# A change to a kernel

A Trainium2 kernel in raw Bass. Each change is traced through the code before it is run; then its result is given, and at the end why.

## The inputs

From the reference program:

~~~python
kernel_name = 'mk_recurrent_d2_jaxref_r8_fd8f37'
~~~

The reference program's inputs, by name, type and shape:

~~~text
L0_attn_x: float32 [4, 512, 512]
L0_attn_wq: float32 [512, 512]
L0_attn_wk: float32 [512, 128]
L0_attn_wv: float32 [512, 128]
L0_attn_wo: float32 [512, 512]
L0_ffn_W_gate: float32 [512, 8]
L0_ffn_b_gate: float32 [8]
L0_ffn_W_e: float32 [8, 512, 512]
L0_ffn_b_e: float32 [8, 512]
L1_attn_Lambda_ri: float32 [64, 2]
L1_attn_p_ri: float32 [64, 2]
L1_attn_q_ri: float32 [64, 2]
L1_attn_Vc_ri: float32 [64, 64, 2]
L1_attn_Ct_ri: float32 [1, 64, 2]
L1_attn_Bp: float32 [64, 1]
L1_attn_D: float32 [1]
L1_attn_log_step: float32 [1]
L1_ffn_weight: float32 [512, 512]
L1_ffn_weight_scale_inv: float32 [4, 4]
L1_ffn_bias: float32 [512]
~~~

## The kernel

This version passes the check below. Parts that the changes do not touch are left out, as marked.

~~~python
from contextlib import ExitStack
import numpy as np
import concourse.bass as bass
from concourse import mybir
from concourse.alu_op_type import AluOpType as ALU
ACT = mybir.ActivationFunctionType
AX = mybir.AxisListType
F32 = mybir.dt.float32
BF16 = mybir.dt.bfloat16
U32 = mybir.dt.uint32
F32R = mybir.dt.float32r
I32 = mybir.dt.int32
P = 128
NB, S, D = 4, 512, 512
KB = D // P
TPB = S // P
NT = NB * TPB
H, HD, KV = 32, 16, 8
R = H // KV
E, TOPK = 8, 2
NS = 64
MT = NT * TOPK + E
MPB = MT // NB
EPS = 1e-5
# ... lines 25 to 31 left out
for _name, _n in (("ident", P), ("mask", P), ("tri", P), ("cos", TPB * 8), ("sin", TPB * 8), ("s4", 16),
                  ("lower", E * E), ("i128", NT), ("i128m", MT + 1), ("tile", MT), ("iota", P), ("tilenum", TOPK * NT), ("part", 1), ("half", 1), ("eps", 1), ("minus", 1), ("sel", E)):
# ... lines 34 to 36 left out
def constants():
# ... lines 38 to 52 left out
    put("i128", P * np.arange(NT)[None, :])
# ... lines 54 to 56 left out
    put("tilenum", np.arange(TOPK * NT)[None, :] % NT)
    put("part", p)
    put("half", -0.5)
    put("eps", EPS)
    put("minus", -1.0)
# ... lines 62 to 65 left out
def due(n):
    return not isinstance(n, int) or n > 0
def nth(b, u):
    return b * (TPB // 2) + u // 2 + 1
# ... lines 70 to 73 left out
class Steps:
    def __init__(self):
        self.base, self.k, self.loop, self.per, self.start = 0, 0, None, 0, 0
    def one(self):
        self.k += 1
        return 1
    def count(self):
        n = self.base + self.k
        assert n > 0
        return n if self.loop is None else (self.loop - self.start) * self.per + n
    def enter(self, loop, per, start=1):
        self.close()
        self.loop, self.per, self.start = loop, per, start
    def leave(self, start, end):
        assert self.k == self.per, (self.k, self.per)
        self.base += self.per * (end - start)
        self.loop, self.k = None, 0
    def close(self):
        self.base += self.k
        self.k = 0
def build(nc, x_d, wq_d, wk_d, wv_d, wo_d, wg_d, bg_d, we_d, be_d, lam_d, p_d, q_d, vct_d, ct_d, bp_d, dd_d,
          step_d, wft_d, sc_d, bf_d, const_d, dft_d, out_d):
    ctx = ExitStack()
    with ctx:
# ... lines 98 to 103 left out
        def sems(name, n):
            return [sem(f"{name}{i}") for i in range(n)]
        xn_d = nc.dram_tensor("xn_rows", [NT * P, D], F32).ap()
# ... lines 107 to 113 left out
        def const(name):
            return cst[:, COLS[name][0]:COLS[name][1]]
        ident = const("ident")
# ... lines 117 to 128 left out
        s_tok = q_tok
# ... lines 130 to 134 left out
        number_b = sb("number_b", [P, TOPK * NT], BF16)
        d_c = sb("d_c", [P, 1])[:, :]
        roots = sb("roots", [P, 2, KB])
        slots = sb("slots", [P, TOPK, NT], U32)
# ... lines 139 to 167 left out
        a_x = sems("a_x", TPB)
        a_stat = sems("a_stat", 2)
        a_rstd = sems("a_rstd", 2)
        a_xn = sems("a_xn", 2)
        a_store = sems("a_store", TPB)
        a_tr = sems("a_tr", 2)
        a_xt = sems("a_xt", 2)
        a_xl = sems("a_xl", 2)
        a_high, a_low = sem("a_high"), sem("a_low")
        a_q = sems("a_q", 2)
        a_kvg = sems("a_kvg", 2)
        a_rope = sems("a_rope", 2)
        a_add = sems("a_add", 2)
        dve_steps, pool_steps = sem("dve_steps"), sem("pool_steps")
# ... lines 182 to 195 left out
        shift = take([P, TPB, 1])
        bgb = take([P, E])
        logit = take([P, NT, E])
# ... lines 199 to 223 left out
        first, second, tot, scan_a, scan_b, pos = (take([P, NT, E], restart=None if n else RB_AT) for n in range(6))
        chosen_b = take([P, NT, E], BF16)
        tiles_of, end_a, end_b = (take([P, E]) for _ in range(3))
        slot_f = take([P, TOPK, NT])
        slot_q = take([P, TOPK, NT])
        slot_p = take([P, TOPK, NT], BF16)
        eid_f = take([P, MT])
        compared = arena[:, RB_AT + 2 * NT * E:RB_AT + 2 * NT * E + MT * E]
        reached = take([P, TOPK * NT, MT + 2], BF16)[:, :, 0:MT + 1]
        of_tile = take([P, TOPK * NT, 2, MT], BF16)
        of_place = take([P, TOPK * NT, P], BF16)
# ... lines 235 to 244 left out
        def sp_a(e):
# ... lines 246 to 257 left out
            def store_and_load(b, more):
                for u in range(TPB):
                    e.wait_ge(a_xn[u % 2], nth(b, u))
# ... lines 261 to 264 left out
            with e.Fori(1, NB - 1) as b:
                store_and_load(b, True)
            store_and_load(NB - 1, False)
        def dve_a(e, st):
            v = nc.vector
            e.wait_ge(a_load, 32)
            def prepare(b, u):
                if (b, u) == (0, 2):
                    e.wait_ge(s4_load, 128)
                    v.tensor_scalar(bp_w[0:NS, :], ident[0:NS, :], 0.0, bp_c[0:NS, :], ALU.mult, ALU.add).then_inc(s4_bw, 1)
                if (b, u) == (0, 1):
                    v.tensor_copy(ident_b[:, :], ident).then_inc(dve_steps, st.one())
                    v.tensor_copy(mask_b[:, :], const("mask")).then_inc(dve_steps, st.one())
                    v.tensor_copy(tri_b[:, :], const("tri")).then_inc(dve_steps, st.one())
                    v.memset(ones_b[:, :], 1.0).then_inc(dve_steps, st.one())
                    v.memset(be3[:, :], 0.0).then_inc(dve_steps, st.one())
                if (b, u) == (0, 3):
                    v.tensor_copy(iota_b[:, :], const("iota")).then_inc(dve_steps, st.one())
                    v.tensor_copy(number_b[:, :], const("tilenum")).then_inc(dve_steps, st.one())
                if (b, u) == (0, 2):
                    v.tensor_copy(sel_e[:, :, :], const("sel").unsqueeze(2).to_broadcast([P, E, P])).then_inc(dve_steps, st.one())
# ... lines 286 to 292 left out
            def bias_parts(parts):
                e.wait_ge(be_load, 48)
                e.wait_ge(dve_steps, st.count())
                for part in parts:
                    rows = slice(32 * part, 32 * part + E)
                    for cut in range(part + 1):
                        v.tensor_copy(be3[rows, :], be_f[rows, :]).then_inc(dve_steps, st.one())
                        e.wait_ge(dve_steps, st.count())
                        if cut < part:
                            v.tensor_tensor(be_f[rows, :], be_f[rows, :], be3[rows, :], ALU.subtract).then_inc(dve_steps, st.one())
                            e.wait_ge(dve_steps, st.count())
            def numerators(c):
# ... lines 305 to 311 left out
                v.tensor_tensor(num[:, c], num[:, c], num_t, ALU.add if c == 0 else ALU.subtract).then_inc(dve_steps, st.one())
                e.wait_ge(dve_steps, st.count())
            def ranks(b, piece):
                shape = [P, TPB, E, E]
                if piece == 0:
                    for u in (2, 3):
                        e.wait_ge(a_rope[u % 2], nth(b, u))
# ... lines 319 to 323 left out
                if piece == 1:
                    e.wait_ge(dve_steps, st.count())
                    lower = const("lower").rearrange("p (e j) -> p e j", e=E).unsqueeze(1).to_broadcast(shape)
                    v.tensor_tensor(equal, equal, lower, ALU.mult).then_inc(dve_steps, st.one())
                    e.wait_ge(dve_steps, st.count())
                    v.tensor_tensor(above, above, equal, ALU.add).then_inc(dve_steps, st.one())
                if piece == 2:
                    e.wait_ge(dve_steps, st.count())
                    v.tensor_reduce(rank, above, AX.X, ALU.add).then_inc(dve_steps, st.one())
                if piece == 3:
# ... lines 334 to 338 left out
                    v.tensor_tensor(chosen_b[:, bass.ts(b, TPB), :], f, s, ALU.add).then_inc(r_chosen, 1)
# ... lines 340 to 342 left out
            def moments(b, u):
                e.wait_ge(dve_steps, st.count())
                alone(e)
                v.bn_aggr(mv[:, u, :], stats[:, u, 0:6]).then_inc(a_stat[u % 2], 1)
# ... lines 347 to 351 left out
            def low(b, u):
                e.wait_ge(a_xt[u % 2], nth(b, u))
                if due(at := nth(b, u) - 1):
# ... lines 355 to 357 left out
            def rope(b, u):
                if due(at := 4 * (nth(b, u) - 1)):
                    e.wait_ge(a_add[u % 2], at)
                for name, w, off, heads, src in (("q", D, 0, H, ps_q), ("k", KV * HD, D, KV, ps_kvg)):
                    e.wait_ge((a_q if name == "q" else a_kvg)[u % 2], nth(b, u))
                    x4 = src[u % 2][:, 0:w].rearrange("p (h d c) -> p h c d", h=heads, c=2)
                    for i, table in enumerate(("cos", "sin")):
                        o4 = rt[:, u % 2, i, off:off + w].rearrange("p (h c d) -> p h c d", h=heads, c=2)
                        tab = const(table)[:, u * 8:u * 8 + 8].unsqueeze(1).unsqueeze(1)
# ... lines 367 to 369 left out
                v.tensor_tensor(logit[:, b * TPB + u, :], ps_kvg[u % 2][:, 2 * KV * HD:KVG], bgb, ALU.add)\
                    .then_inc(a_rope[u % 2], 1)
            def ahead(b, u, more, n, stage):
                if u + n < TPB or more:
                    stage(b + (u + n) // TPB, (u + n) % TPB)
            def sequence(b, more):
                for u in range(TPB):
                    ahead(b, u, more, 3, statistics)
                    ahead(b, u, more, 1, low)
                    ahead(b, u, more, 3, moments)
# ... lines 380 to 398 left out
            st.close()
            sequence(0, True)
            st.close()
            with e.Fori(1, NB - 1) as b:
                st.enter(b, TPB * (1 + 4 + 1) + 7)
                sequence(b, True)
            st.leave(1, NB - 1)
# ... lines 406 to 409 left out
            st.close()
# ... lines 411 to 417 left out
        def dve_s4(e, st, b, h):
# ... lines 419 to 424 left out
            tab = const("s4").rearrange("p (c k) -> p c k", c=4)
            if h == 0:
# ... lines 427 to 434 left out
                v.tensor_scalar(den_r, lam_r, col[:, 4:5], col[:, 0:1], ALU.mult, ALU.add).then_inc(dve_steps, st.one())
                v.tensor_scalar(den_a, lam_i, col[:, 3:4], None, ALU.mult).then_inc(dve_steps, st.one())
                v.tensor_scalar(den_i, lam_r, col[:, 5:6], col[:, 1:2], ALU.mult, ALU.add).then_inc(dve_steps, st.one())
                v.tensor_scalar(den_b, lam_i, col[:, 4:5], None, ALU.mult).then_inc(dve_steps, st.one())
                e.wait_ge(dve_steps, st.count())
                tt(den_r, den_r, den_a, ALU.add)
                tt(den_i, den_i, den_b, ALU.add)
            if h == 1:
                tt(den_a, den_r, den_r, ALU.mult)
                tt(den_b, den_i, den_i, ALU.mult)
                tt(den_a, den_a, den_b, ALU.add)
# ... lines 446 to 452 left out
            for c, x, y, op in ((0, n_r, n_i, ALU.add), (1, n_i, n_r, ALU.subtract)):
# ... lines 454 to 456 left out
                if h == 3 + 2 * c:
                    tt(big[2], big[0], big[1], op)
                    v.tensor_reduce(part_sum[:, c], big[2], AX.X, ALU.add).then_inc(dve_steps, st.one())
# ... lines 460 to 475 left out
            tt(hx[:, 1], hx[:, 1], hx[:, 2], ALU.add)
            y_r, y_i, x_r, x_i = hx[:, 0, :, 0], hx[:, 1, :, 0], hx[:, 0, :, 1], hx[:, 1, :, 1]
            v.tensor_scalar(x_r, x_r, 1.0, None, ALU.add).then_inc(dve_steps, st.one())
# ... lines 479 to 481 left out
            tt(sq, sq, w_r, ALU.add)
# ... lines 483 to 485 left out
            for w, a, b, op in ((w_r, y_r, y_i, ALU.add), (w_i, y_i, y_r, ALU.subtract)):
# ... lines 487 to 491 left out
            for c, x, y, op in ((0, w_r, w_i, ALU.subtract), (1, w_i, w_r, ALU.add)):
# ... lines 493 to 497 left out
        def dve_taps(e, st):
# ... lines 499 to 503 left out
            v.tensor_tensor(taps[:, P:P + 1], taps[:, P:P + 1], d_c, ALU.add).then_inc(s4_row, 1)
            st.close()
# ... lines 506 to 528 left out
        def pool_a(e, st):
            g = nc.gpsimd
            e.wait_ge(a_load, 32)
            def inverse_root(b, u):
                e.wait_ge(a_stat[u % 2], nth(b, u))
                g.tensor_tensor(rstd[:, u, :], mv[:, u, 1:2], const("eps"), ALU.add).then_inc(pool_steps, st.one())
                g.tensor_tensor(shift[:, u, :], mv[:, u, 0:1], const("minus"), ALU.mult).then_inc(pool_steps, st.one())
                e.wait_ge(pool_steps, st.count())
                g.tensor_tensor(rstd[:, u, :], rstd[:, u, :], const("half"), ALU.pow).then_inc(pool_steps, st.one())
                e.wait_ge(pool_steps, st.count())
                g.tensor_tensor(shift[:, u, :], shift[:, u, :], rstd[:, u, :], ALU.mult).then_inc(a_rstd[u % 2], 1)
            def constant_columns():
                for par in range(2):
                    e.wait_ge(a_xn[par], NT // 2)
                g.memset(kstk[:, :, 112:P], 1.0).then_inc(pool_steps, st.one())
                g.memset(mstk, 0.0).then_inc(pool_steps, st.one())
                g.memset(qstk[:, :, :, 112:P], 0.0).then_inc(pool_steps, st.one())
                g.memset(vb[:, :, :, HD:HD + 1], 1.0).then_inc(pool_steps, st.one())
                e.wait_ge(pool_steps, st.count())
                g.memset(vb[:, :, :, HD + 1:], 0.0).then_inc(b_init, 1)
            def add(b, u):
                e.wait_ge(a_rope[u % 2], nth(b, u))
                alone(e)
                for w, off, heads, dst in ((D, 0, H, q_tok), (KV * HD, D, KV, k_tok)):
                    xc, xs = (rt[:, u % 2, i, off:off + w].rearrange("p (h c d) -> p h c d", h=heads, c=2) for i in (0, 1))
                    o = dst[:, b, u, :].rearrange("p (h c d) -> p h c d", h=heads, c=2)
                    for c, op in ((0, ALU.subtract), (1, ALU.add)):
                        i = g.tensor_tensor(o[:, :, c, :], xc[:, :, c, :], xs[:, :, 1 - c, :], op)
                        i.then_inc(a_add[u % 2], 1)
            def sequence(b, more):
                for u in range(TPB):
                    if u + 3 < TPB or more:
                        inverse_root(b + (u + 3) // TPB, (u + 3) % TPB)
                    if isinstance(b, int) and b == NB - 1 and u == 2:
                        constant_columns()
                    add(b, u)
            for u in range(3):
                inverse_root(0, u)
            st.close()
            sequence(0, True)
            st.close()
            with e.Fori(1, NB - 1) as b:
                st.enter(b, 3 * TPB)
                sequence(b, True)
            st.leave(1, NB - 1)
            sequence(NB - 1, False)
            st.close()
        def act_a(e):
            def normalise(b, u):
                e.wait_ge(a_rstd[u % 2], nth(b, u))
                if due(at := nth(b, u) - 1):
# ... lines 580 to 582 left out
                elif due(at := b * 16):
                    e.wait_ge(a_store[u + 2], at)
                nc.scalar.activation(xn[:, u % 2, :], xin[:, u, :], ACT.Identity, bias=shift[:, u, :], scale=rstd[:, u, :])\
# ... lines 586 to 589 left out
            def lift(b, u):
                e.wait_ge(a_tr[u % 2], nth(b, u))
                if due(at := nth(b, u) - 1):
# ... lines 593 to 617 left out
            with e.Fori(1, NB - 1) as b:
                sequence(b, True)
            sequence(NB - 1, False)
            for par in range(2):
                e.wait_ge(a_kvg[par], NT // 2)
            for x in range(E - E // NB, E):
                e.dma_start(w_e[:, x], we_d[x].rearrange("(k p) n -> p k n", p=P)).then_inc(e_load, 16)
        def pe_a(e):
            t = nc.tensor
            e.wait_ge(a_load, 32)
            def turn(b, u):
                e.wait_ge(a_xn[u % 2], nth(b, u))
                if due(at := nth(b, u) - 1):
# ... lines 631 to 634 left out
            def sequence(b, more):
                for u in range(TPB):
                    if u + 1 < TPB or more:
                        turn(b + (u + 1) // TPB, (u + 1) % TPB)
                    e.wait_ge(a_xl[u % 2], nth(b, u))
                    if due(at := nth(b, u) - 1):
# ... lines 641 to 653 left out
            with e.Fori(1, NB - 1) as b:
                sequence(b, True)
            sequence(NB - 1, False)
        def dve_route(e, st, h):
# ... lines 658 to 661 left out
            def running(a, spare, last, n):
                step = 1
                while step < n:
                    o = last if 2 * step >= n else spare
                    v.tensor_copy(o[:, 0:step], a[:, 0:step]).then_inc(dve_steps, st.one())
                    tt(o[:, step:], a[:, step:], a[:, 0:n - step], ALU.add)
                    a, spare, step = o, a, 2 * step
                return a
            if h < 0:
# ... lines 671 to 675 left out
                incl = running(tot, scan_a, scan_b, NT)
                tt(pos, pos, incl, ALU.add)
                n_e = incl[:, NT - 1, :]
                cmp = compared[:, 0:E * NT].rearrange("p (e i) -> p e i", e=E)
                tt(cmp, n_e.unsqueeze(2).to_broadcast([P, E, NT]), const("i128").unsqueeze(1).to_broadcast([P, E, NT]), ALU.is_gt)
                v.tensor_reduce(end_b, cmp, AX.X, ALU.add).then_inc(dve_steps, st.one())
# ... lines 682 to 688 left out
                tt(pos, pos, end_b.unsqueeze(1).to_broadcast([P, NT, E]), ALU.add)
            if h == 0:
                for k, pick in enumerate((first, second)):
                    tt(pick, pick, pos, ALU.mult)
                    v.tensor_reduce(slot_f[:, k, :], pick, AX.X, ALU.add).then_inc(dve_steps, st.one())
                    e.wait_ge(dve_steps, st.count())
                v.tensor_copy(slots[:, :, :], slot_f).then_inc(dve_steps, st.one())
                shape = [P, TOPK * NT, MT + 1]
                flat = slot_f.rearrange("p k n -> p (k n)")
                tt(reached, flat.unsqueeze(2).to_broadcast(shape), const("i128m").unsqueeze(1).to_broadcast(shape), ALU.is_ge)
                place = slot_q.rearrange("p k n -> p (k n)")
                v.tensor_reduce(place, reached, AX.X, ALU.add).then_inc(dve_steps, st.one())
                e.wait_ge(dve_steps, st.count())
                v.tensor_scalar(place, place, -1.0, float(-P), ALU.add, ALU.mult).then_inc(dve_steps, st.one())
                e.wait_ge(dve_steps, st.count())
                v.tensor_tensor(slot_p.rearrange("p k n -> p (k n)"), place, flat, ALU.add).then_inc(r_slots, 1)
                e.wait_ge(r_slots, 1)
            if h == 1:
                place = slot_p.rearrange("p k n -> p (k n)").unsqueeze(2).to_broadcast([P, TOPK * NT, P])
                v.tensor_tensor(of_place, place, iota_b[:, :].unsqueeze(1).to_broadcast([P, TOPK * NT, P]), ALU.is_equal)\
                    .then_inc(r_place, 1)
                shape = [P, TOPK * NT, MT]
# ... lines 711 to 713 left out
                v.tensor_scalar(of_tile[:, :, 0, :], of_tile[:, :, 0, :], const("part"), None, ALU.mult).then_inc(r_tile, 1)
                cmp = compared.rearrange("p (i e) -> p i e", e=E)
                tt(cmp, end_a.unsqueeze(1).to_broadcast([P, MT, E]), const("tile").unsqueeze(2).to_broadcast([P, MT, E]), ALU.is_le)
                v.tensor_reduce(eid_f, cmp, AX.X, ALU.add).then_inc(dve_steps, st.one())
# ... lines 718 to 721 left out
        def dve_tokens(e, st):
# ... lines 723 to 726 left out
            v.tensor_tensor(eid_f, eid_f, bank[7][:, 0:MT], ALU.add).then_inc(dve_steps, st.one())
# ... lines 728 to 735 left out
        def pe_back(e):
# ... lines 737 to 739 left out
            for n in range(TOPK * NT):
                i = t.matmul(bank[7][:, 0:2 * MT], of_place[:, n, :], of_tile[:, n].rearrange("p c i -> p (c i)"),
                             start=(n == 0), stop=(n == TOPK * NT - 1))
# ... lines 743 to 784 left out
        m_x, m_st = sems("m_x", 2), sems("m_st", 2)
# ... lines 786 to 807 left out
        def phase_a_over(e):
            for u in range(TPB):
                e.wait_ge(a_add[u % 2], 4 * NT // 2)
                e.wait_ge(a_store[u], 16 * NB)
        def pool_b(e, st):
# ... lines 813 to 820 left out
            def k_parts(b, h):
                if due(at := nth_of(NTU, b, h, 0)):
                    e.wait_ge(b_tq, at)
                e.wait_ge(pool_steps, st.count())
# ... lines 825 to 829 left out
                g.tensor_copy(twice(0, 32), k.unsqueeze(2).to_broadcast(shape)).then_inc(pool_steps, st.one())
                g.tensor_copy(kstk[:, :, 96:112], k).then_inc(pool_steps, st.one())
                e.wait_ge(pool_steps, st.count())
                alone(e)
                g.tensor_tensor(krest, k, kstk[:, :, 0:HD], ALU.subtract).then_inc(pool_steps, st.one())
                e.wait_ge(pool_steps, st.count())
                alone(e)
                g.tensor_copy(twice(32, 64), krest.unsqueeze(2).to_broadcast(shape)).then_inc(pool_steps, st.one())
                e.wait_ge(pool_steps, st.count())
# ... lines 839 to 858 left out
            def go(b, more):
                for h in range(NG):
                    if h == 0:
                        values(b)
                    if h + 2 < NG or more:
                        k_parts(*next_group(b, h, 2))
                    select(b, h)
                    if not due(b) and h == 1:
                        e.wait_ge(r_tokens, 1)
                        gather(0, 0)
                        gather(0, 1)
                    for m in tiles_at(b, h):
                        if m is not None and (m + 2 < MPB or more):
                            gather(b + (m + 2) // MPB, (m + 2) % MPB)
            k_parts(0, 0)
            k_parts(0, 1)
            go(0, True)
            st.close()
            with e.Fori(1, NB - 1) as b:
                st.enter(b, 4 * NG)
                go(b, True)
            st.leave(1, NB - 1)
            go(NB - 1, False)
            st.close()
# ... lines 883 to 907 left out
        def dve_b(e, st):
# ... lines 909 to 931 left out
            def normalise(b, h):
# ... lines 933 to 938 left out
                half = o2[:, :, (h % 2) * R * HD:(h % 2 + 1) * R * HD].rearrange("p t (r d) -> p t r d", r=R)
                v.tensor_tensor(half, o4[:, :, :, 0:HD], rsum.unsqueeze(3).to_broadcast([P, TPB, R, HD]), ALU.mult)\
                    .then_inc(b_on, 1)
            def go(b, more):
                for h in range(NG):
                    for n in range(NJ):
                        if h + 1 < NG or more:
                            maxima(*next_group(b, h, 1), n)
                        if n == 0 and h > 0:
                            normalise(b, h - 1)
                        if n == 0 and h == 0 and due(b):
                            normalise(b - 1, NG - 1)
                        if 2 <= n < 8 and (h + 2 < NG or more):
                            q_parts(e, st, *next_group(b, h, 2), n - 2)
                    if h + 1 < NG or more:
                        maxima_parts(*next_group(b, h, 1))
                    dve_s4(e, st, b, h)
                    if not due(b) and h < 2:
                        dve_route(e, st, h)
                    if h + 1 < NG or more:
                        maxima_rows(*next_group(b, h, 1))
                    if not due(b) and h == 1:
                        dve_tokens(e, st)
# ... lines 962 to 969 left out
            st.close()
            go(0, True)
            st.close()
            with e.Fori(1, NB - 1) as b:
                st.enter(b, NG * (6 + 3 + 1) + 9 + 6 + 2 * 4 + 1)
                go(b, True)
            st.leave(1, NB - 1)
            go(NB - 1, False)
# ... lines 978 to 980 left out
            st.close()
        def projected(e, b, u, from_bank=7):
            e.wait_ge(b_p, b * TPB + (u + 1))
            e.wait_ge(b_q, nth_of(1, b, NG, 0))
            nc.scalar.copy(s_tok[:, b, u, :], bank[from_bank][:, :]).then_inc(b_s, 1)
        def act_b(e):
# ... lines 987 to 1026 left out
            def go(b, more):
                for h in range(NG):
                    first, second = tiles_at(b, h)
                    late = h >= TPB and second is None
                    for n in range(NJ):
                        exps(b, h, n)
                        if n == TURN_AT and first is not None:
                            expert_x(b, first)
                    if not late and first is not None:
                        expert_y(b, first)
                    if h == 0 and due(b):
                        pair_out(b - 1, NG // 2 - 1)
                    if h % 2 == 0 and h:
                        pair_out(b, h // 2 - 1)
                    if second is not None:
                        expert_x(b, second)
                    if h + 2 < NG or more:
                        for i in range(NTU):
                            turned(*next_group(b, h, 2), i)
                    output(b, h)
                    if late and first is not None:
                        expert_y(b, first)
                    if h < TPB and due(b):
                        projected(e, b - 1, h)
                    if h == TPB:
                        first_pair(b)
                    if second is not None:
                        expert_y(b, second)
# ... lines 1055 to 1057 left out
            go(0, True)
            with e.Fori(1, NB - 1) as b:
                go(b, True)
            go(NB - 1, False)
# ... lines 1062 to 1065 left out
        def pe_b(e):
            t = nc.tensor
            for par in range(2):
                e.wait_ge(a_rope[par], NT // 2)
            e.wait_ge(b_init, 1)
            def turn(b, h, i):
# ... lines 1072 to 1077 left out
                elif h == 1 and not due(b):
                    e.wait_ge(b_te, NTU)
                elif due(at := nth_of(NMU, b, h, -NMU)):
# ... lines 1081 to 1187 left out
            def go(b, more):
                for h in range(NG):
# ... lines 1190 to 1211 left out
                    for n in range(NJ):
                        if h + 1 < NG or more:
                            scores_1(*next_group(b, h, 1), n)
                        scores_2(b, h, n)
                        if first is None:
                            continue
                        if n == TURN_AT:
                            expert(b, h, first, 0)
                        elif n in (LATE_AT if late else QUARTERS_AT):
                            expert(b, h, first, (LATE_AT if late else QUARTERS_AT).index(n) + 1)
                    if h == 0 and due(b):
                        turn_pair(b - 1, NG // 2 - 1, first_tiles_by(b, h))
                    if h % 2 == 0 and h:
                        turn_pair(b, h // 2 - 1, first_tiles_by(b, h))
                    if second is not None:
                        expert(b, h, second, 0)
                    transposes(0)
                    values(b, h, 0)
                    filler(0)
                    transposes(1)
                    values(b, h, 1)
                    values(b, h, 2)
                    transposes(2)
                    filler(1)
                    values(b, h, 3)
                    maxima(0)
                    filler(2)
                    maxima(1)
                    filler(3)
                    turn_out(b, h)
            for h in range(2):
                for i in range(NTU):
                    turn(0, h, i)
                if h == 0:
                    pe_route(e)
            for n in range(NJ):
                scores_1(0, 0, n)
            for i in range(NMU):
                turn_maxima(0, 0, i, False)
            go(0, True)
            with e.Fori(1, NB - 1) as b:
                go(b, True)
            go(NB - 1, False)
            turn_pair(NB - 1, NG // 2 - 1, NB * MPB)
            for u in range(TPB):
                for k in range(KB):
                    if u == 0 and k == 0:
                        e.wait_ge(s4_row, 1)
                    project(NB - 1, u, k, NB * MPB, 7 - u % 2)
        def sp_b(e):
            for u in range(TPB):
                e.wait_ge(a_kvg[u % 2], NT // 2)
            e.dma_start(wo, wo_d.rearrange("(k p) n -> p k n", p=P)).then_inc(b_wo, 16)
            def go(b):
                for m in range(MPB):
                    e.wait_ge(m_ye, b * MPB + (m + 1))
                    e.dma_start(y_t[b * MPB + m], yo[:, m % 2, :]).then_inc(m_st[m % 2], 16)
            go(0)
            with e.Fori(1, NB) as b:
                go(b)
        w_lin, c_x, c_g_o = w_e[:, 0], w_e[:, 1], w_e[:, 7]
        c_y = w_e[:, 2:4].rearrange("p e (t k) d -> p (e t) k d", k=TOPK)
        dft = w_e[:, 4:6]
        c_xn = w_e[:, 6, 0:2]
        c_g, c_o = c_g_o[:, 0:2], c_g_o[:, 2:4]
        c_xh = parts("c_xh", [P, 2, KB, P], "arena", 0)
        c_xl = parts("c_xl", [P, 2, KB, P], "arena", 2 * D)
        w_high = parts("w_high", [P, KB, D], "arena", OT_END)
        w_low = parts("w_low", [P, KB, D], "w_e", 0)
        toep_high = parts("toep_high", [P, D], "arena", OT_END + KB * D)
        toep_low = parts("toep_low", [P, D], "toep", 0)
        c_st = take([P, TPB, 8])
        c_mv = take([P, TPB, 2])
        c_rstd = take([P, TPB, 1])
        c_shift = take([P, TPB, 1])
        c_bias = take([P, D])
        c_scale = take([P, KB, KB])
        c_slot = take([P, TPB, TOPK, 1], U32)
        taps = take([P, P + D])
        c_dft = sem("c_dft")
        c_w, c_ws, c_ts = sem("c_w"), sem("c_ws"), sem("c_ts")
# ... lines 1293 to 1299 stand in the diff
        def gate(e, b, u):
            e.wait_ge(c_z[u % 2], nth(b, u))
            nc.scalar.activation(c_y[:, u, 1, :], c_y[:, u, 0, :], ACT.Silu, scale=1.0 / TOPK).then_inc(c_gate[u % 2], 1)
        def sp_c(e):
            e.wait_ge(m_y, NB * MPB)
            e.dma_start(dft, dft_d.rearrange("c (k p) n -> p c k n", p=P)).then_inc(c_dft, 16)
            e.dma_start(w_lin, wft_d.rearrange("(k p) n -> p k n", p=P)).then_inc(c_w, 16)
            e.dma_start(c_bias, bf_d.partition_broadcast(P)).then_inc(c_w, 16)
            e.dma_start(c_scale, sc_d.partition_broadcast(P)).then_inc(c_w, 16)
            for u in range(TPB):
                e.dma_start(c_x[:, u, :], x_t[u]).then_inc(c_ld[u], 16)
            sp_taps(e)
            def store(b, u):
                e.wait_ge(c_done[u % 2], nth(b, u))
                e.dma_start(out_t[b * TPB + u], c_o[:, u % 2, :]).then_inc(c_out[u], 16)
            def go(b, more):
                for u in range(TPB):
                    if more:
                        e.wait_ge(c_x1[u % 2], nth(b, u))
                        e.dma_start(c_x[:, u, :], x_t[(b + 1) * TPB + u]).then_inc(c_ld[u], 16)
                    if u >= 2:
                        store(b, u - 2)
                    elif due(b):
                        store(b - 1, u + 2)
            go(0, True)
            with e.Fori(1, NB - 1) as b:
                go(b, True)
            go(NB - 1, False)
            for u in (2, 3):
                store(NB - 1, u)
            for u in range(TPB):
                e.wait_ge(c_out[u], 16 * NB)
        def pool_c(e, st):
            g = nc.gpsimd
            e.wait_ge(m_y, NB * MPB)
            for par in range(2):
                e.wait_ge(m_st[par], 16 * NB * MPB // 2)
            def rows(b, u):
                if due(at := 32 * b):
                    e.wait_ge(c_ga[u], at)
                alone(e)
                g.tensor_copy(c_slot[:, u], slots[:, :, bass.ds(b * TPB + u, 1)]).then_inc(c_idx, 1)
                e.wait_ge(c_idx, b * TPB + u + 1)
                if due(at := nth(b, u) - 2):
                    e.wait_ge(c_x1[u % 2], at)
                alone(e)
# ... lines 1346 to 1387 stand in the diff
            w4 = w_lin.rearrange("p k (o c) -> p k o c", o=KB)
            sc4 = c_scale.rearrange("p o k -> p k o").unsqueeze(3)
            for k in range(KB):
                i = v.tensor_tensor(w4[:, k], w4[:, k], sc4[:, k].to_broadcast([P, KB, P]), ALU.mult)
                i.then_inc(c_ws, 1)
            for par in range(2):
                e.wait_ge(m_st[par], 16 * NB * MPB // 2)
            for k in range(KB):
                e.wait_ge(c_ws, k + 1)
                v.tensor_copy(w_high[:, k], w_lin[:, k]).then_inc(c_ws, 1)
            for k in range(KB):
                e.wait_ge(c_ws, KB + k + 1)
# ... lines 1400 to 1408 stand in the diff
            def layer_in(b, u):
                e.wait_ge(c_ld[u], b * 16 + 16)
                e.wait_ge(dve_steps, st.count())
                v.tensor_tensor(s_tok[:, b, u, :], s_tok[:, b, u, :], c_x[:, u, :], ALU.add).then_inc(c_x1[u % 2], 1)
            def statistics(b, u):
                e.wait_ge(c_x1[u % 2], nth(b, u))
                alone(e)
                v.bn_stats(c_st[:, u, 0:6], s_tok[:, b, u, :]).then_inc(dve_steps, st.one())
# ... lines 1417 to 1423 stand in the diff
                    e.wait_ge(c_conv[u % 2], at)
                v.tensor_tensor(c_xl[:, u % 2].rearrange("p k t -> p (k t)"), bank[u % 2][:, :],
                                c_xh[:, u % 2].rearrange("p k t -> p (k t)").bitcast(F32), ALU.subtract).then_inc(c_lo[u % 2], 1)
            def bias(b, u):
                e.wait_ge(c_lin[u % 2], nth(b, u))
                if due(at := nth(b, u) - 1):
                    e.wait_ge(c_prod[u % 2], at)
                v.tensor_tensor(c_g[:, u % 2, :], bank[2 + u % 2][:, :], c_bias, ALU.add).then_inc(c_pre[u % 2], 1)
            def product(b, u):
                e.wait_ge(c_conv[u % 2], nth(b, u))
                e.wait_ge(c_sil[u % 2], nth(b, u))
                if u >= 2:
                    e.wait_ge(c_out[u - 2], 16 * b + 16)
                elif due(at := 16 * b):
                    e.wait_ge(c_out[u + 2], at)
                v.tensor_tensor(c_o[:, u % 2, :], bank[4 + u % 2][:, :], c_g[:, u % 2, :], ALU.mult).then_inc(c_prod[u % 2], 1)
            def go(b, more):
                for u in range(TPB):
                    ahead = (b + (u + 3) // TPB, (u + 3) % TPB) if u + 3 < TPB or more else None
                    if ahead:
                        gated(*ahead)
                    if u + 1 < TPB or more:
                        low(b + (u + 1) // TPB, (u + 1) % TPB)
                    if ahead:
                        layer_in(*ahead)
# ... lines 1449 to 1467 stand in the diff
            v.tensor_tensor(toep_low[:, :], toep[:, :], toep_high[:, :].bitcast(F32), ALU.subtract).then_inc(c_ts, 1)
            e.wait_ge(b_s, NB * TPB)
            low(0, 0)
            st.close()
# ... lines 1472 to 1481 stand in the diff
            def go(b, more):
                for u in range(TPB):
                    if u + 1 < TPB or more:
                        lift(b + (u + 1) // TPB, (u + 1) % TPB)
                    if u + 2 < TPB or more:
                        norm(b + (u + 2) // TPB, (u + 2) % TPB)
                    e.wait_ge(c_pre[u % 2], nth(b, u))
                    a.activation(c_g[:, u % 2, :], c_g[:, u % 2, :], ACT.Silu).then_inc(c_sil[u % 2], 1)
                    if more:
                        gate(e, b + 1, u)
            def norm(b, u):
                e.wait_ge(c_r[u % 2], nth(b, u))
                if due(at := nth(b, u) - 1):
                    e.wait_ge(c_tr[u % 2], at)
                a.activation(c_xn[:, u % 2, :], s_tok[:, b, u, :], ACT.Identity, bias=c_shift[:, u, :], scale=c_rstd[:, u, :])\
                    .then_inc(c_n[u % 2], 1)
            def lift(b, u):
                e.wait_ge(c_tr[u % 2], nth(b, u))
                if due(at := nth(b, u) - 1):
                    e.wait_ge(c_conv[u % 2], at)
                a.copy(c_xh[:, u % 2].rearrange("p k t -> p (k t)"), bank[u % 2][:, :]).then_inc(c_te[u % 2], 1)
            norm(0, 0)
            norm(0, 1)
            lift(0, 0)
            go(0, True)
            with e.Fori(1, NB - 1) as b:
                go(b, True)
            go(NB - 1, False)
        def pe_c(e):
            t = nc.tensor
            e.wait_ge(c_ws, 3 * KB)
            e.wait_ge(c_ts, 1)
            e.wait_ge(b_m, NB * NG * NJ)
            e.wait_ge(b_e, NB * NG * NJ)
            def turn(b, u):
                e.wait_ge(c_n[u % 2], nth(b, u))
                if due(at := nth(b, u) - 1):
                    e.wait_ge(c_lo[u % 2], at)
                for k in range(KB):
                    i = t.transpose(bank[u % 2][:, k * P:(k + 1) * P], c_xn[:, u % 2, k * P:(k + 1) * P], ident)
                i.then_inc(c_tr[u % 2], 1)
            def work(b, u):
                e.wait_ge(c_lo[u % 2], nth(b, u))
                if due(at := nth(b, u) - 1):
                    e.wait_ge(c_prod[u % 2], at)
                passes = [(c_xh, 0), (c_xh, 1), (c_xl, 0)]
                for k in range(KB):
                    for n, (x, part) in enumerate(passes):
                        i = t.matmul(bank[2 + u % 2][:, :], x[:, u % 2, k, :], (w_high, w_low)[part][:, k, :],
                                     start=(k + n == 0), stop=(k + n == KB + 1))
                i.then_inc(c_lin[u % 2], 1)
                for k in range(KB):
                    for n, (x, part) in enumerate(passes):
                        i = t.matmul(bank[4 + u % 2][:, k * P:], x[:, u % 2, k, :],
                                     (toep_high, toep_low)[part][:, 0:D - k * P],
                                     start=(k + n == 0), stop=(k + n == KB + 1), skip_group_check=True)
                i.then_inc(c_conv[u % 2], 1)
            def go(b, more):
                for u in range(TPB):
                    if u + 1 < TPB or more:
                        turn(b + (u + 1) // TPB, (u + 1) % TPB)
                    work(b, u)
            turn(0, 0)
            go(0, True)
            with e.Fori(1, NB - 1) as b:
                go(b, True)
            go(NB - 1, False)
        @block.sync
        def _(e):
            sp_a(e)
            sp_b(e)
            sp_c(e)
        @block.vector
        def _(e):
            st = Steps()
            dve_a(e, st)
            dve_b(e, st)
            dve_c(e, st)
        @block.gpsimd
        def _(e):
# ... lines 1562 to 1591 left out
~~~

## The check

Each version is built for the chip and then run in the instruction-level simulator with its race detector on. The run must end, and the outputs must be finite and agree with the reference within bounds. A version can fail by a data race, a semaphore race, a deadlock, NaN or inf, wrong values, a read of memory that it has not written, or a refusal by the build. The simulator fills memory that was never written with NaN and refuses most reads of bytes that still belong to an earlier tile.

## Change 1, to the kernel above

~~~diff
--- before.py
+++ after.py
@@ -1293,7 +1293,7 @@
         c_lo = sems("c_lo", 2)
         c_ld, c_ga = sems("c_ld", TPB), sems("c_ga", TPB)
         c_idx = sem("c_idx")
-        c_z, c_gate, c_x1, c_stat, c_r, c_n = (sems(n, 2) for n in ("c_z", "c_gate", "c_x1", "c_stat", "c_r", "c_n"))
+        c_z, c_gate, c_x1, c_stat, c_root, c_r, c_n = (sems(n, 2) for n in ("c_z", "c_gate", "c_x1", "c_stat", "c_root", "c_r", "c_n"))
         c_tr, c_te, c_lin, c_conv, c_pre, c_sil, c_prod, c_done = (
             sems(n, 2) for n in ("c_tr", "c_te", "c_lin", "c_conv", "c_pre", "c_sil", "c_prod", "c_done"))
         c_out = sems("c_out", TPB)
@@ -1346,42 +1346,28 @@
                 for k in range(TOPK):
                     e.indirect_dma_start(c_y[:, u, k, :], None, y_d, bass.IndirectOffsetOnAxis(ap=c_slot[:, u, k, :], axis=0))\
                      .then_inc(c_ga[u], 16)
-            def root(b, u):
+            def inverse_root(b, u):
                 e.wait_ge(c_stat[u % 2], nth(b, u))
-                g.tensor_tensor(c_rstd[:, u, :], c_mv[:, u, 1:2], const("eps"), ALU.add).then_inc(pool_steps, st.one())
-                g.tensor_tensor(c_shift[:, u, :], c_mv[:, u, 0:1], const("minus"), ALU.mult).then_inc(pool_steps, st.one())
-                e.wait_ge(pool_steps, st.count())
-                g.tensor_tensor(c_rstd[:, u, :], c_rstd[:, u, :], const("half"), ALU.pow).then_inc(pool_steps, st.one())
-                e.wait_ge(pool_steps, st.count())
-                g.tensor_tensor(c_shift[:, u, :], c_shift[:, u, :], c_rstd[:, u, :], ALU.mult).then_inc(c_r[u % 2], 1)
-            def total(b, u):
-                e.wait_ge(c_prod[u % 2], nth(b, u))
+                g.tensor_tensor(c_rstd[:, u, :], c_mv[:, u, 1:2], const("half"), ALU.pow).then_inc(c_root[u % 2], 1)
+            def experts(b, u):
+                e.wait_ge(c_ga[u], b * 32 + 32)
                 alone(e)
-                g.tensor_tensor(c_o[:, u % 2, :], c_o[:, u % 2, :], s_tok[:, b, u, :], ALU.add).then_inc(c_done[u % 2], 1)
-            def go(b, more):
-                for u in range(TPB):
-                    if u + 1 < TPB or more:
-                        root(b + (u + 1) // TPB, (u + 1) % TPB)
-                    if more:
-                        rows(b + 1, u)
-                    if u >= 2:
-                        total(b, u - 2)
-                    elif due(b):
-                        total(b - 1, u + 2)
+                g.tensor_tensor(c_y[:, u, 0, :], c_y[:, u, 0, :], c_y[:, u, 1, :], ALU.add).then_inc(c_z[u % 2], 1)
             for u in range(TPB):
                 rows(0, u)
-            root(0, 0)
-            st.close()
-            go(0, True)
-            st.close()
-            with e.Fori(1, NB - 1) as b:
-                st.enter(b, TPB * 3)
-                go(b, True)
-            st.leave(1, NB - 1)
-            go(NB - 1, False)
-            for u in (2, 3):
-                total(NB - 1, u)
-            st.close()
+            for u in range(TPB):
+                experts(0, u)
+            rows(1, 0)
+            for u in range(3):
+                inverse_root(0, u)
+            for b in range(NB):
+                for u in range(TPB):
+                    if TPB * b + u + 5 < NT:
+                        rows(b + (u + 5) // TPB, (u + 5) % TPB)
+                    if b + 1 < NB:
+                        experts(b + 1, u)
+                    if TPB * b + u + 3 < NT:
+                        inverse_root(b + (u + 3) // TPB, (u + 3) % TPB)
         def dve_scale(e):
             v = nc.vector
             e.wait_ge(c_w, 48)
@@ -1400,9 +1386,6 @@
                 v.tensor_tensor(w_low[:, k], w_lin[:, k], w_high[:, k].bitcast(F32), ALU.subtract).then_inc(c_ws, 1)
         def dve_c(e, st):
             v = nc.vector
-            def experts(b, u):
-                e.wait_ge(c_ga[u], b * 32 + 32)
-                v.tensor_tensor(c_y[:, u, 0, :], c_y[:, u, 0, :], c_y[:, u, 1, :], ALU.add).then_inc(c_z[u % 2], 1)
             def gated(b, u):
                 e.wait_ge(c_gate[u % 2], nth(b, u))
                 v.tensor_tensor(s_tok[:, b, u, :], s_tok[:, b, u, :], c_y[:, u, 1, :], ALU.mult).then_inc(dve_steps, st.one())
@@ -1417,7 +1400,17 @@
             def moments(b, u):
                 e.wait_ge(dve_steps, st.count())
                 alone(e)
-                v.bn_aggr(c_mv[:, u, :], c_st[:, u, 0:6]).then_inc(c_stat[u % 2], 1)
+                v.bn_aggr(c_mv[:, u, :], c_st[:, u, 0:6]).then_inc(dve_steps, st.one())
+            def guarded(b, u):
+                e.wait_ge(dve_steps, st.count())
+                v.tensor_scalar(c_mv[:, u, 1:2], c_mv[:, u, 1:2], EPS, None, ALU.add).then_inc(c_stat[u % 2], 1)
+            def shift(b, u):
+                e.wait_ge(c_root[u % 2], nth(b, u))
+                v.scalar_tensor_tensor(out=c_shift[:, u, :], in0=c_mv[:, u, 0:1], scalar=-1.0, in1=c_rstd[:, u, :],
+                                       op0=ALU.mult, op1=ALU.mult).then_inc(c_r[u % 2], 1)
+            def total(b, u):
+                e.wait_ge(c_prod[u % 2], nth(b, u))
+                v.tensor_tensor(c_o[:, u % 2, :], c_o[:, u % 2, :], s_tok[:, b, u, :], ALU.add).then_inc(c_done[u % 2], 1)
             def low(b, u):
                 e.wait_ge(c_te[u % 2], nth(b, u))
                 if due(at := nth(b, u) - 1):
@@ -1449,19 +1442,25 @@
                     bias(b, u)
                     if ahead:
                         statistics(*ahead)
-                    if more:
-                        experts(b + 1, u)
                     if ahead:
                         moments(*ahead)
+                    if u > 0:
+                        total(b, u - 1)
+                    elif due(b):
+                        total(b - 1, TPB - 1)
+                    if ahead:
+                        guarded(*ahead)
                     product(b, u)
-            for u in range(TPB):
-                experts(0, u)
+                    if ahead:
+                        shift(*ahead)
             e.wait_ge(b_s, TPB)
             for u in range(3):
                 gated(0, u)
                 layer_in(0, u)
                 statistics(0, u)
                 moments(0, u)
+                guarded(0, u)
+                shift(0, u)
             e.wait_ge(s4_toep, 16)
             v.tensor_copy(toep_high[:, :], toep[:, :]).then_inc(dve_steps, st.one())
             e.wait_ge(dve_steps, st.count())
@@ -1472,10 +1471,11 @@
             go(0, True)
             st.close()
             with e.Fori(1, NB - 1) as b:
-                st.enter(b, TPB * 2)
+                st.enter(b, TPB * 3)
                 go(b, True)
             st.leave(1, NB - 1)
             go(NB - 1, False)
+            total(NB - 1, TPB - 1)
             st.close()
         def act_c(e):
             a = nc.scalar
~~~

### Trace

1. Diff hunks, in order.
- Semaphores: adds `c_root` (two, by parity of u).
- `pool_c`: `root` becomes `inverse_root`, one pow on `c_mv`, `c_rstd`, incrementing `c_root`. `experts` arrives from DVE (`c_y`, `c_ga`, `c_z`). `total` leaves. The loop becomes a static Python loop with `rows` five tiles ahead.
- `dve_c` definitions: `experts` leaves. `moments` increments `dve_steps`. New: `guarded` (adds EPS, increments `c_stat`), `shift` (`c_shift`, increments `c_r`), `total` (`c_o`, `c_done`).
- `dve_c` loop and prelude: `total` one tile behind, then `guarded`, `product`, `shift`. The prelude gains `guarded` and `shift`.
- `st.enter(b, TPB * 3)`, and a final `total(NB - 1, TPB - 1)`.

Number tiles t = 4b+u, 0 to 15.

2. Does `c_root` fit and count correctly? The Trainium skill's overview gives the 256 semaphores on the core, of which some are reserved. The full list is not printed, but the build grows by two only. `inverse_root` runs on Pool for t = 0,1,2 and then t+3 while t+3 < 16, so each tile occurs once in order. Tile 6 is (1,2): nth = 2+1+1 = 4, and even tiles 0,2,4,6 have incremented four times. The counts agree.

3. Is the arithmetic unchanged? `guarded` makes var+EPS, `const("half")` holds -0.5, so `c_rstd` is (var+EPS)^-0.5. `shift` computes (mean * -1.0) * rstd. The same values result. All four operands start at partition 0 in SBUF, so the Vector page's different-quadrant hang does not apply. Local `shift` in `dve_c` hides the outer buffer only inside `dve_c`, where `c_shift` is the one used.

4. Is the `moments` to `guarded` read-after-write ordered on DVE? The Trainium skill's Vector page says queue order alone does not make it safe. `guarded` has `e.wait_ge(dve_steps, st.count())`, and the count includes the increment of `moments`; `total` between them takes no step. In the prelude they are adjacent, and the same wait covers that.

5. Does the loop's step count agree with the constant? Per u in the middle trip: `gated` 1, `statistics` 1, `moments` 1; `low`, `layer_in`, `bias`, `total`, `guarded`, `product`, `shift` none. 3 * 4 = 12 = `TPB * 3`, so the assertion in `leave` holds. Pool takes no steps in `pool_c` now and has no Fori there, so the missing `close` calls cost nothing within it.

6. `c_mv` and `c_rstd` reuse four tiles later. `moments(t+4)` overwrites `c_mv[u]`, whose Pool reader was `inverse_root(t)`; DVE waited `c_root` in `shift(t)`. Ordered. Pool's `c_rstd` write for tile i waits `c_stat` from `guarded(i)`, in DVE iteration i-3 after `bias(i-3)`, which waits `c_lin`. PE issued `work(i-3)` after `turn(i-4)`, which waited `c_n` from `norm(i-4)`, the last ACT reader. DVE's own `shift(i)` write is later still and covered by the same chain. `shift(i-4)` also read `c_rstd`, and the wait on `c_stat` follows it: ACT's `norm(i-4)` had waited for `c_r` from it. `norm(i)` waits only `c_r`, but the path Pool `c_root` to DVE `shift` to `c_r` orders the `c_rstd` write too.

7. `experts` on Pool. Do the gathers land first? `e.wait_ge(c_ga[u], b * 32 + 32)` needs both 16s of this batch, and the next batch's gather for that u is issued only later by Pool, so no partial counts mix. For b=1,u=0: `rows(1,0)` precedes the loop, then `experts(1,0)` at t=0 waits 64. For t=11, `experts(3,3)` uses `rows(3,3)`, issued at t=10. In the loop `rows` is always one tile ahead of its `experts`.

8. Can `rows` overwrite `c_y` still in use? `rows(1,0)` waits `c_x1[0]` >= nth(1,0)-2 = 1, that is `layer_in(0,0)`. That follows a `dve_steps` wait covering `gated(0,0)`, which waited `c_gate`, which followed `c_z` from `experts(0,0)`. So reader and writers are done. The index copy waits `c_ga[u]` for the old gathers; `c_idx` increments in tile order, so `b * TPB + u + 1` is exact.

9. Prelude deadlock? Pool: rows 0-3, experts 0-3, then `rows(1,0)` wants `layer_in(0,0)`. DVE reaches that after `gated(0,0)`, which needs `gate(0,0)`. The calls of `gate` for batch 0 are not printed; `gate` itself waits only for `c_z`, given before. DVE then does `guarded(0,0)` and waits in `shift`; Pool reaches `inverse_root(0,0)` and increments `c_root`. Tiles 1 and 2 repeat this with no further Pool wait between.

10. Steady-state deadlock? At t, Pool: `rows(t+5)` wants `c_x1` of tile t+1, given by DVE at iteration t-2; `experts(t+4)` wants its gather; `inverse_root(t+3)` wants `guarded` in DVE iteration t. DVE iteration t wants `gate(t+3)`, issued by ACT at t-1, wanting Pool `experts(t+3)` at t-1, which precedes Pool's `inverse_root(t+2)`. That in turn stands after `inverse_root(t+1)`, from DVE iteration t-2. Each edge goes back.
ACT iteration t: `norm(t+2)` wants `shift(t+2)`, last in DVE iteration t-1, after `product(t-1)`, which wants `c_sil` from ACT t-1. The Silu there precedes `gate`. DVE `low(t+1)` wants ACT `lift(t+1)`, wanting PE `turn(t+1)`, wanting `norm(t+1)` from ACT t-1. No cycle closes. At t=12 the last `ahead` is tile 15; Pool's last `inverse_root` is also at t=12.

11. Stores. `product(0,2)` waits `c_out[0]` >= 16. SP at b=0,u=2 first waits `c_x1[0]` >= 2 (tile 2, prelude), then `store(0,0)` waits `c_done[0]` >= 1 from `total(0,0)` in DVE t=1, before `product(0,2)` at t=2. At t=4, `product(1,0)` waits `c_out[2]` >= 16; `total(0,2)` ran at t=3, and SP needs `c_x1[0]` >= 3, tile 4, given in t=1. At t=5, `layer_in(2,0)` needs the load SP issues at b=1,u=0 before `store(0,2)`. The end: `total` 14 at t=15, 15 after; SP stores both.

12. `total` data: it waits `c_prod` for the product's `c_o`; `s_tok` was finished before `statistics` waited `c_x1`. The next product into that half waits `c_out`, behind `c_done`. PSUM is not touched by new code.

13. Build legality: `tensor_scalar(..., EPS, None, ALU.add)` matches a printed call form. `scalar_tensor_tensor` has no other printed use, and the body of `alone` is left out, so its absence before `shift` cannot be judged from these lines. Pool's operands in `experts` and `inverse_root`, `c_y`, `c_mv`, `c_rstd` and `const("half")`, are all SBUF, as the PSUM rule demands.

14. Weighing: no fault was found. The riskiest new access is Pool's `experts` on `c_y` beside ACT's `gate` and the next gather; `c_ga`, `c_z` and the `c_x1` wait in `rows` close it. The remaining doubt is the build's acceptance of `scalar_tensor_tensor`. The version should pass.

Verdict before the run: it passes the check (chance of passing: 85 in 100).

### Result

The version passed the check. It also gave the right result on a Trainium2 chip.

## Why change 1 passed

A near version deadlocked:

~~~text
DeadlockException: Deadlock detected!
simulate(): machine quiescent with 8 timeline(s) still parked — deadlock:
  Core 0: ACT waits for PL, PL waits for DVE, DVE waits for ACT.
  The program has branches, so an instruction said to be still to come may never run.
  Core 0: ACT is stuck at I-6993 (Activation, kernel.py:1302): c_z0 (Sem202) is 2 and must be >= 3. PL I-4978 (TensorTensor, kernel.py:1355) would add 1, but comes 9 instructions after I-4963, where PL is stuck; 3 more instructions would add to it.
[cut]
~~~

From that version to this one:

~~~diff
--- before.py
+++ after.py
@@ -1354,24 +1354,19 @@
                 alone(e)
                 g.tensor_tensor(c_y[:, u, 0, :], c_y[:, u, 0, :], c_y[:, u, 1, :], ALU.add).then_inc(c_z[u % 2], 1)
-            def go(b, more):
-                for u in range(TPB):
-                    if u + 3 < TPB or more:
-                        inverse_root(b + (u + 3) // TPB, (u + 3) % TPB)
-                    if more:
-                        rows(b + 1, u)
-                    if u > 0 and more:
-                        experts(b + 1, u - 1)
-                    elif u == 0 and due(b):
-                        experts(b, TPB - 1)
             for u in range(TPB):
                 rows(0, u)
             for u in range(TPB):
                 experts(0, u)
+            rows(1, 0)
             for u in range(3):
                 inverse_root(0, u)
-            go(0, True)
-            with e.Fori(1, NB - 1) as b:
-                go(b, True)
-            go(NB - 1, False)
+            for b in range(NB):
+                for u in range(TPB):
+                    if TPB * b + u + 5 < NT:
+                        rows(b + (u + 5) // TPB, (u + 5) % TPB)
+                    if b + 1 < NB:
+                        experts(b + 1, u)
+                    if TPB * b + u + 3 < NT:
+                        inverse_root(b + (u + 3) // TPB, (u + 3) % TPB)
         def dve_scale(e):
             v = nc.vector
~~~

The version rests on Pool running each `experts` before an `inverse_root` that depends on it. The loop calls `rows(t+5)`, `experts(t+4)`, `inverse_root(t+3)`, with t = 4b+u.

DVE in iteration t runs `gated(t+3)` before `guarded(t+3)`. `gated(t+3)` waits for `c_gate` from `gate(t+3)`, and that waits for `c_z` from `experts(t+3)`. Here Pool issues this call in iteration t-1, so no wait points forward.

The near version put `inverse_root(t+3)` first and `experts(t+3)` last in the same iteration. Pool then waits for `c_stat` from `guarded(t+3)`, DVE for `c_gate` from `gate(t+3)`, and ACT for `c_z` from `experts(t+3)`, which stands behind the stuck Pool instruction. That is the message's "ACT waits for PL, PL waits for DVE, DVE waits for ACT".

The value fits tile 4: `c_z0` "is 2 and must be >= 3", because tiles 0 and 2 have incremented it and `gate(1,0)` needs nth(1,0) = 3. Likely I-4963 belongs to `inverse_root(1,0)`; the message does not name the call.

The extra `rows(1, 0)` before the loop issues the gather that `experts(1,0)` needs at t = 0. The deciding rule, that an in-order queue must not hold an increment behind a wait that depends on it, comes from the code and the message.

The trace in hindsight. Step 10 decided it: `experts(t+3)` at Pool iteration t-1 precedes `inverse_root(t+2)`, so every wait points back. That is the order whose absence stopped the near version.

Step 3 is false in "All four operands start at partition 0 in SBUF": `shift` has three tensor operands (`c_shift`, `c_mv`, `c_rstd`), and its scalar -1.0 is an immediate with no partition. The conclusion about quadrants stands. Step 6 is inexact in "`norm(i)` waits only `c_r`": from tile 2 on it also waits for `c_tr`. The ordering through `c_r` that the step draws stands.

Step 9 rested on left-out calls of `gate` for batch 0, and step 13 on the left-out body of `alone`. The result settles that the build accepts `scalar_tensor_tensor`, that the semaphores fit, and that the simulator's race check raised nothing; the chip run gave the right result.

To carry over. When work moves onto another in-order engine, follow each producer through the other engines back to its own queue, and check that no wait ahead of it there depends on its increment in the same iteration.
